# Message phase: 64-row tiled factor products and token transposes, with a part-major `tok` layout

A Trainium2 kernel in raw Bass, reviewed for correctness before it was run.

## The reference

~~~python
import numpy as np
import jax
import jax.numpy as jnp
def _softmax(x, axis=-1):
    return jax.nn.softmax(x, axis=axis)
def _gelu(x):
    return jax.nn.gelu(x, approximate=True)
def _silu(x):
    return jax.nn.silu(x)
def _sigmoid(x):
    return jax.nn.sigmoid(x)
def _layernorm(x, axis=-1, eps=1e-05):
    m = jnp.mean(x, axis=axis, keepdims=True)
    v = jnp.var(x, axis=axis, keepdims=True)
    return (x - m) / jnp.sqrt(v + eps)
def _scatter_add(tgt, idx, src, axis=0):
    return tgt.at[idx].add(src)
def _segment_sum(src, seg, n):
    return jax.ops.segment_sum(src, seg, n)
kernel_name = 'mk_hybrid_d1_jaxref_r8_ecb210'
def setup_inputs(seed: int=0):
    np.random.seed(seed)
    _w = jnp.asarray
    def _L0_attn_a_setup():
        import jax, jax.numpy as jnp
        import numpy as np
        import math
        HEADS = 16
        LN_EPS = 1e-05
        def _layernorm(x, w, b):
            mu = jnp.mean(x, axis=-1, keepdims=True)
            var = jnp.mean((x - mu) ** 2, axis=-1, keepdims=True)
            return (x - mu) * jax.lax.rsqrt(var + LN_EPS) * w + b
        key = jax.random.key(seed)
        ks = jax.random.split(key, 8)
        b, t, e = (2, 256, 128)
        s = e // HEADS
        sc = 1.0 / math.sqrt(e)
        inp = {'x': jax.random.normal(ks[0], (b, t, e), dtype=jnp.float32), 'Wk': jax.random.normal(ks[1], (e, e), dtype=jnp.float32) * sc, 'Wq': jax.random.normal(ks[2], (e, e), dtype=jnp.float32) * sc, 'Wv': jax.random.normal(ks[3], (e, e), dtype=jnp.float32) * sc, 'Wo': jax.random.normal(ks[4], (e, e), dtype=jnp.float32) * sc, 'bo': jnp.zeros((e,), dtype=jnp.float32), 'kln_w': jnp.ones((s,), dtype=jnp.float32), 'kln_b': jnp.zeros((s,), dtype=jnp.float32), 'qln_w': jnp.ones((s,), dtype=jnp.float32), 'qln_b': jnp.zeros((s,), dtype=jnp.float32)}
        return inp
    _L0_attn_a_in = _L0_attn_a_setup()
    def _L0_attn_b_setup():
        import jax, jax.numpy as jnp
        import numpy as np
        BSZ, SEQ, DZ = (4, 256, 128)
        C, R = (16, 64)
        SCALE = 0.03125
        REG_H = 1.0
        key = jax.random.key(seed)
        k1, k2, k3 = jax.random.split(key, 3)
        qz = jax.random.normal(k1, (BSZ, SEQ, DZ), dtype=jnp.float32)
        ternary_factor_u = jax.random.normal(k2, (C * R, DZ), dtype=jnp.float32) * 0.02
        ternary_factor_v = jax.random.normal(k3, (C * R, DZ), dtype=jnp.float32) * 0.02
        return {'qz': qz, 'ternary_factor_u': ternary_factor_u, 'ternary_factor_v': ternary_factor_v}
    _L0_attn_b_in = _L0_attn_b_setup()
    def _L0_ffn_setup():
        import jax, jax.numpy as jnp
        import numpy as np
        HIDDEN = 128
        INTER = 512
        NUM_EXPERTS = 8
        TOP_K = 2
        EPS = 1e-05
        def _layer_norm(x, g, b):
            m = jnp.mean(x, axis=-1, keepdims=True)
            v = jnp.mean(jnp.square(x - m), axis=-1, keepdims=True)
            return (x - m) * jax.lax.rsqrt(v + EPS) * g + b
        key = jax.random.key(seed)
        ks = jax.random.split(key, 8)
        s = 0.02
        return {'x': jax.random.normal(ks[0], (4, 256, HIDDEN), dtype=jnp.float32), 'ln1_g': jnp.ones((HIDDEN,), jnp.float32), 'ln1_b': jnp.zeros((HIDDEN,), jnp.float32), 'attn_w': jax.random.normal(ks[1], (HIDDEN, HIDDEN), jnp.float32) * s, 'ln2_g': jnp.ones((HIDDEN,), jnp.float32), 'ln2_b': jnp.zeros((HIDDEN,), jnp.float32), 'gate_w': jax.random.normal(ks[2], (NUM_EXPERTS, HIDDEN), jnp.float32) * s, 'gate_proj': jax.random.normal(ks[3], (NUM_EXPERTS, INTER, HIDDEN), jnp.float32) * s, 'up_proj': jax.random.normal(ks[4], (NUM_EXPERTS, INTER, HIDDEN), jnp.float32) * s, 'down_proj': jax.random.normal(ks[5], (NUM_EXPERTS, HIDDEN, INTER), jnp.float32) * s}
    _L0_ffn_in = _L0_ffn_setup()
    _d = {'L0_attn_a_x': _L0_attn_a_in['x'], 'L0_attn_a_Wk': _L0_attn_a_in['Wk'], 'L0_attn_a_Wq': _L0_attn_a_in['Wq'], 'L0_attn_a_Wv': _L0_attn_a_in['Wv'], 'L0_attn_a_Wo': _L0_attn_a_in['Wo'], 'L0_attn_a_bo': _L0_attn_a_in['bo'], 'L0_attn_a_kln_w': _L0_attn_a_in['kln_w'], 'L0_attn_a_kln_b': _L0_attn_a_in['kln_b'], 'L0_attn_a_qln_w': _L0_attn_a_in['qln_w'], 'L0_attn_a_qln_b': _L0_attn_a_in['qln_b'], 'L0_attn_b_ternary_factor_u': _L0_attn_b_in['ternary_factor_u'], 'L0_attn_b_ternary_factor_v': _L0_attn_b_in['ternary_factor_v'], 'L0_ffn_ln1_g': _L0_ffn_in['ln1_g'], 'L0_ffn_ln1_b': _L0_ffn_in['ln1_b'], 'L0_ffn_attn_w': _L0_ffn_in['attn_w'], 'L0_ffn_ln2_g': _L0_ffn_in['ln2_g'], 'L0_ffn_ln2_b': _L0_ffn_in['ln2_b'], 'L0_ffn_gate_w': _L0_ffn_in['gate_w'], 'L0_ffn_gate_proj': _L0_ffn_in['gate_proj'], 'L0_ffn_up_proj': _L0_ffn_in['up_proj'], 'L0_ffn_down_proj': _L0_ffn_in['down_proj']}
    _x0 = _d['L0_attn_a_x']
    _d['L0_attn_a_x'] = jax.random.normal(jax.random.fold_in(jax.random.key(seed), 1), (4, 1024, 128), dtype=_x0.dtype)
    del _x0
    return _d
def reference(L0_attn_a_x, L0_attn_a_Wk, L0_attn_a_Wq, L0_attn_a_Wv, L0_attn_a_Wo, L0_attn_a_bo, L0_attn_a_kln_w, L0_attn_a_kln_b, L0_attn_a_qln_w, L0_attn_a_qln_b, L0_attn_b_ternary_factor_u, L0_attn_b_ternary_factor_v, L0_ffn_ln1_g, L0_ffn_ln1_b, L0_ffn_attn_w, L0_ffn_ln2_g, L0_ffn_ln2_b, L0_ffn_gate_w, L0_ffn_gate_proj, L0_ffn_up_proj, L0_ffn_down_proj):
    def _L0_attn_a_ref(x, Wk, Wq, Wv, Wo, bo, kln_w, kln_b, qln_w, qln_b):
        import jax, jax.numpy as jnp
        import numpy as np
        import math
        HEADS = 16
        LN_EPS = 1e-05
        def _layernorm(x, w, b):
            mu = jnp.mean(x, axis=-1, keepdims=True)
            var = jnp.mean((x - mu) ** 2, axis=-1, keepdims=True)
            return (x - mu) * jax.lax.rsqrt(var + LN_EPS) * w + b
        b, t, e = x.shape
        h = HEADS
        s = e // h
        scale = 1.0 / math.sqrt(s)
        k = (x @ Wk).reshape(b, t, h, s)
        q = (x @ Wq).reshape(b, t, h, s)
        v = (x @ Wv).reshape(b, t, h, s)
        k = _layernorm(k, kln_w, kln_b)
        q = _layernorm(q, qln_w, qln_b)
        dot = jnp.einsum('bqhs,bkhs->bhqk', q, k) * scale
        causal = jnp.tril(jnp.ones((t, t), dtype=bool))
        dot = jnp.where(causal, dot, -jnp.inf)
        attn = jax.nn.softmax(dot, axis=-1)
        out = jnp.einsum('bhqk,bkhs->bqhs', attn, v).reshape(b, t, e)
        return out @ Wo + bo
    def _L0_attn_b_ref(qz, ternary_factor_u, ternary_factor_v):
        import jax, jax.numpy as jnp
        import numpy as np
        BSZ, SEQ, DZ = (4, 256, 128)
        C, R = (16, 64)
        SCALE = 0.03125
        REG_H = 1.0
        bsz, seq_len, _ = qz.shape
        qz_u = qz @ ternary_factor_u.T * SCALE
        qz_v = qz @ ternary_factor_v.T * SCALE
        qz_u = qz_u.reshape(bsz, seq_len, C, R).transpose(0, 2, 1, 3)
        qz_v = qz_v.reshape(bsz, seq_len, C, R).transpose(0, 2, 1, 3)
        message_F = jnp.einsum('bcsr,bctr->bcst', qz_u, qz_v)
        qh = jax.nn.sigmoid(message_F / REG_H)
        qh_v1 = jnp.einsum('bcst,bctr->bcsr', qh, qz_v)
        qh_v2 = jnp.einsum('bcst,bcsr->bctr', qh, qz_u)
        qh_v1 = qh_v1.transpose(0, 2, 1, 3).reshape(bsz, seq_len, C * R)
        qh_v2 = qh_v2.transpose(0, 2, 1, 3).reshape(bsz, seq_len, C * R)
        message_G = (qh_v1 @ ternary_factor_u + qh_v2 @ ternary_factor_v) * SCALE
        return message_G
    def _L0_ffn_ref(x, ln1_g, ln1_b, attn_w, ln2_g, ln2_b, gate_w, gate_proj, up_proj, down_proj):
        import jax, jax.numpy as jnp
        import numpy as np
        HIDDEN = 128
        INTER = 512
        NUM_EXPERTS = 8
        TOP_K = 2
        EPS = 1e-05
        def _layer_norm(x, g, b):
            m = jnp.mean(x, axis=-1, keepdims=True)
            v = jnp.mean(jnp.square(x - m), axis=-1, keepdims=True)
            return (x - m) * jax.lax.rsqrt(v + EPS) * g + b
        B, S, H = x.shape
        h = x + jnp.einsum('bsh,oh->bso', _layer_norm(x, ln1_g, ln1_b), attn_w)
        t = _layer_norm(h, ln2_g, ln2_b).reshape(-1, H)
        T = t.shape[0]
        logits = jnp.einsum('th,eh->te', t, gate_w)
        top_vals, top_idx = jax.lax.top_k(logits, TOP_K)
        rw = jax.nn.softmax(top_vals, axis=-1)
        comb = jnp.zeros((T, NUM_EXPERTS), dtype=t.dtype)
        comb = comb.at[jnp.arange(T)[:, None], top_idx].add(rw)
        out = jnp.zeros_like(t)
        for e in range(NUM_EXPERTS):
            g = jnp.einsum('th,ih->ti', t, gate_proj[e])
            u = jnp.einsum('th,ih->ti', t, up_proj[e])
            oe = jnp.einsum('ti,hi->th', jax.nn.silu(g) * u, down_proj[e])
            out = out + comb[:, e:e + 1] * oe
        return h + out.reshape(B, S, H)
    x = L0_attn_a_x
    x = x + _L0_attn_a_ref(_layernorm(x, axis=-1), L0_attn_a_Wk, L0_attn_a_Wq, L0_attn_a_Wv, L0_attn_a_Wo, L0_attn_a_bo, L0_attn_a_kln_w, L0_attn_a_kln_b, L0_attn_a_qln_w, L0_attn_a_qln_b)
    x = x + _L0_ffn_ref(_layernorm(x, axis=-1), L0_ffn_ln1_g, L0_ffn_ln1_b, L0_ffn_attn_w, L0_ffn_ln2_g, L0_ffn_ln2_b, L0_ffn_gate_w, L0_ffn_gate_proj, L0_ffn_up_proj, L0_ffn_down_proj)
    x = x + _L0_attn_b_ref(_layernorm(x, axis=-1), L0_attn_b_ternary_factor_u, L0_attn_b_ternary_factor_v)
    x = x + _L0_ffn_ref(_layernorm(x, axis=-1), L0_ffn_ln1_g, L0_ffn_ln1_b, L0_ffn_attn_w, L0_ffn_ln2_g, L0_ffn_ln2_b, L0_ffn_gate_w, L0_ffn_gate_proj, L0_ffn_up_proj, L0_ffn_down_proj)
    return x
_drawn_inputs = setup_inputs
def setup_inputs(seed=0):
    import zlib
    import numpy as np
    out = dict(_drawn_inputs(seed))
    spreads = {'L0_attn_a_bo': (0.0, 0.1),
     'L0_attn_a_kln_w': (1.0, 0.6),
     'L0_attn_a_kln_b': (0.0, 0.8),
     'L0_attn_a_qln_w': (1.0, 0.6),
     'L0_attn_a_qln_b': (0.0, 0.677),
     'L0_ffn_ln1_g': (1.0, 0.2),
     'L0_ffn_ln1_b': (0.0, 0.417),
     'L0_ffn_ln2_g': (1.0, 0.6),
     'L0_ffn_ln2_b': (0.0, 0.8)}
    factors = {'L0_attn_b_ternary_factor_u': 8.0,
     'L0_attn_b_ternary_factor_v': 8.0,
     'L0_ffn_gate_w': 8.0,
     'L0_ffn_gate_proj': 8.0,
     'L0_ffn_up_proj': 8.0,
     'L0_ffn_down_proj': 8.0}
    for name, (base, spread) in spreads.items():
        noise = np.random.default_rng([zlib.crc32(name.encode()), seed]).standard_normal(out[name].shape)
        drawn = base * np.exp(spread * noise) if base else spread * noise
        out[name] = jnp.asarray(drawn.astype(out[name].dtype))
    for name, factor in factors.items():
        out[name] = (out[name] * factor).astype(out[name].dtype)
    return out
~~~

## The kernel before

This version passed the check below.

Parts that the change does not touch are left out, as marked.

~~~python
from contextlib import ExitStack
import concourse.bass as bass
from concourse import mybir
F32 = mybir.dt.float32
F32R = mybir.dt.float32r
BF16 = mybir.dt.bfloat16
U32 = mybir.dt.uint32
I32 = mybir.dt.int32
ALU = mybir.AluOpType
ACT = mybir.ActivationFunctionType
AX = mybir.AxisListType
P = 128
BATCH, SEQ, DIM = 4, 1024, 128
TILES = SEQ // P
ALL = BATCH * TILES
HALF = 512
EPS = 1e-5
HEADS, HD = 16, 8
GROUP = 4
GROUPS = HEADS // GROUP
STACK = P // GROUP
MASKED = -1e30
CH, RANK = 16, 64
MSG_SCALE = 0.03125
EXPERTS, INTER = 8, 512
BLOCKS = INTER // P
UNITS = EXPERTS * BLOCKS
GTOK = 4
TOP = 2
UNROLL = 8
HALVES = 2
HALF_NB = -(-(TOP * ALL // HALVES + EXPERTS - 1) // UNROLL) * UNROLL
NB = HALVES * HALF_NB
AHEAD = 6
RING = 4
ROW = DIM + 2
DUMP = TOP * (ALL // HALVES) * P
# ... lines 38 to 57 left out
MOMENT_LINKS = 6
# ... lines 59 to 89 left out
def setup_phase(nc, d, k):
    with ExitStack() as ctx, ExitStack() as phase:
        def sb(name, shape, dt=F32):
            return ctx.enter_context(nc.sbuf_tensor(name, shape, dt))
        sems = []
        def sem(name):
            sems.append(ctx.enter_context(nc.semaphore(name)))
# ... lines 97 to 101 left out
        vec_rows = ctx.enter_context(nc.psum_tensor("vec_rows", [P, HALF], F32))
        small_turned = ctx.enter_context(nc.psum_tensor("small_turned", [P, HALF], F32))
        row_numbers = ctx.enter_context(nc.psum_tensor("row_numbers", [P, HALF], F32))
# ... lines 105 to 132 left out
        def _(act):
            act.wait_ge(small_full, 1)
            act.copy(k["attn_wT"][:, :], small_turned[:, 0:DIM])
            act.copy(k["gate_wT"][:, :], small_turned[:, DIM:DIM + EXPERTS]).then_inc(copied, 1)
        @block.gpsimd
        def _(pool):
            pool.memset(k["ident"][:, :], 0.0).then_inc(ident_zero, 1)
            pool.memset(k["mask"][:, :], 0.0).then_inc(ident_zero, 1)
            pool.wait_ge(ident_zero, 2)
# ... lines 142 to 156 left out
        def _(dve):
            dve.memset(ones_row[:, :], 1.0).then_inc(ones_done, 1)
            dve.wait_ge(ident_done, 1)
            dve.tensor_copy(k["ident16"][:, :], k["ident"][:, :]).then_inc(ident16_done, 1)
            dve.memset(k["v1"][:, :, :, HD + 1:STACK], 0.0)
            dve.memset(k["v1"][:, :, :, HD:HD + 1], 1.0)
# ... lines 163 to 183 left out
        def _(pe):
# ... lines 185 to 190 left out
            pe.transpose(small_turned[:, DIM:DIM + EXPERTS], small_raw[0:EXPERTS, 1, :],
                         k["ident"][0:EXPERTS, 0:EXPERTS]).then_inc(small_full, 1)
            pe.wait_ge(below_done, 1)
            pe.matmul(row_numbers[:, 0:1], k["below"][:, :], k["ones"][:, 0:1], start=True, stop=True)
# ... lines 195 to 198 left out
def attention_phase(nc, d, k):
    RINGS = 6
    HALVES_OF = 2
    HALF_T = TILES // HALVES_OF
    SCORE_UNITS, MAX_UNITS = 38, 39
    UNITS_AHEAD = 3 + TILES + 4 + MAX_UNITS + 2
    UNITS_BEFORE = UNITS_AHEAD + SCORE_UNITS + MAX_UNITS + 4 + 1
    UNITS_BATCH = GROUPS * (SCORE_UNITS + MAX_UNITS + 4 + 2 + 2) + 2 + TILES + 2 + 2
    LINKS_BATCH = 30
    with ExitStack() as ctx, ExitStack() as phase:
        def sb(name, shape, dt=F32):
            return ctx.enter_context(nc.sbuf_tensor(name, shape, dt))
        sems = []
        def sem(name):
            sems.append(ctx.enter_context(nc.semaphore(name)))
# ... lines 214 to 235 left out
        OPENING_TILES = (range(0, 2), range(2, 4), range(4, 8))
        banks = [ctx.enter_context(nc.psum_tensor(f"a_bank{i}", [P, HALF], F32)) for i in range(RINGS)]
        o_acc = ctx.enter_context(nc.psum_tensor("a_o_acc", [P, SEQ], F32))
# ... lines 239 to 268 left out
        SCORES, MAXES = list(score_units()), list(max_units())
        assert len(SCORES) == SCORE_UNITS and len(MAXES) == MAX_UNITS
        LAST_OF = [max(i for i, s in enumerate(SCORES) if s[0] == j) for j in range(TILES)]
        DIAGONAL = {max(i for i, s in enumerate(SCORES) if s[0] == j and s[3] == j * P): j for j in range(TILES)}
        FIRST_HIGH = min(i for i, s in enumerate(SCORES) if s[3] == HALF)
        MAXES_LOW = sum(1 for m in MAXES if m[0] < HALF_T)
        PLACE = (1, 3, 5, 7, 9, 11, 13, 15, 16, 17, 19, 21, 22, 23, 24, 26, 28, 30, 32, 34, 35, 36, 36, 37)
# ... lines 276 to 359 left out
        def _(sp):
# ... lines 361 to 363 left out
            def clear_sent(name):
                for rows in k["sent_rows", name]:
                    for n in range(0, HALF_NB, RING):
                        sp.dma_start(rows[n * P:(n + RING) * P, :].rearrange("(n p) e -> p n e", p=P), k["clear_rows"][:, :, :]).then_inc(rows_clear, 16)
            def spread(u, g):
                u.wait_emptied(sp, u.n)
                for h in range(GROUP):
                    rows = head_rows(h)
                    sp.dma_start(k_apart[g % 2][rows, h, :].bitcast(F32), kT[g % 2][rows, :].bitcast(F32)).then_inc(k_spread, 16)
            def group(u, g, prev, prep, follows):
                for what, n in sequence(g, prev, prep, follows):
# ... lines 375 to 394 left out
        def _(pe):
# ... lines 396 to 437 left out
            def weigh(u, b, g, j, made):
                G = GROUPS * b + g
# ... lines 440 to 530 left out
        def _(act):
# ... lines 532 to 540 left out
            def empty_z(u, tiles):
                src = u.next()
                u.wait_full(act)
                act.copy(zT[:, tiles[0] * P:(tiles[-1] + 1) * P], src[:, 0:len(tiles) * P]).then_inc(u.free(), 1)
            def projected(u, t):
                src = u.next()
                u.wait_full(act)
                act.copy(qk[:, t, :, :, :].rearrange("p a h s -> p (a h s)"), src[:, 0:2 * DIM])
                act.copy(v_next[:, t, :, :].rearrange("p h s -> p (h s)"), src[:, 2 * DIM:3 * DIM]).then_inc(u.free(), 1)
                return u.n
            def values(u, made):
                for n in made:
                    u.wait_emptied(act, n)
                act.copy(v1[:, :, :, 0:HD], v_next[:, :, :, :]).then_inc(v_ready, 1)
            def empty(u, dst):
                src = u.next()
                u.wait_full(act)
                act.copy(dst, src[:, :]).then_inc(u.free(), 1)
            def weights(u, n):
                j, h, heads, q0, q1 = SCORES[n]
# ... lines 561 to 563 left out
            def empty_out(G):
                act.wait_ge(weighed, G + 1)
                act.copy(oT[:, :], o_acc[:, :]).then_inc(o_free, 1)
            def group(u, b, g, prev, prep, follows, projects=()):
                G, ahead = GROUPS * b + g, (g + 1) % GROUPS
# ... lines 569 to 624 left out
        def _(pool):
# ... lines 626 to 628 left out
            def affine(nb, a, heads=slice(0, HEADS)):
                one = qk[:, :, a, heads, :]
                rows = [P, TILES, heads.stop - heads.start, HD]
                pool.wait_ge(rstd_ready, nb + 1)
                pool.tensor_tensor(one, one, qk_rstd[:, a, :, heads].unsqueeze(3).broadcast_to(rows), ALU.mult).then_inc(scaled_done, 1)
                for i in range(2):
                    w = k["ln_rows"][:, (2 * a + i) * HD:(2 * a + i + 1) * HD].unsqueeze(1).unsqueeze(1).broadcast_to(rows)
# ... lines 636 to 656 left out
            def group(u, b, g, prev, prep, follows, projects=()):
                G = GROUPS * b + g
# ... lines 659 to 699 left out
        def _(dve):
# ... lines 701 to 763 left out
            def maxima_unit(u, n):
                qt, h, heads, k0, k1, _, part = MAXES[n]
                src = by_head(u.next(), k1 - k0, heads)
                u.wait_full(dve)
                dve.tensor_reduce(maxima[:, qt, h:h + heads, part], src, AX.X, ALU.max).then_inc(u.free(), 1)
                return u.n
            def shift(u, link, g, n, made):
# ... lines 771 to 867 left out
def moe_phase(nc, d, k, name, first_time, out_dram=None):
    GROUPS_ALL = ALL // GTOK
    HALF_GROUPS = GROUPS_ALL // HALVES
    COLS = GTOK * DIM
    DOWNS = EXPERTS
    CHUNKS = 3 * EXPERTS
    RAWS = 12
    FACTOR_PARTS = CH * DIM // HALF
    HALF_TILES = ALL // HALVES
    FLAT = HALF_TILES * EXPERTS
    SENT = TOP * HALF_TILES
    LEAD = 6
    HALF_STEPS = HALF_NB // UNROLL
    with ExitStack() as ctx, ExitStack() as phase:
        def sb(n, shape, dt=F32):
            return ctx.enter_context(nc.sbuf_tensor(f"{name}_{n}", shape, dt))
        sems = []
        def sem(n):
            sems.append(ctx.enter_context(nc.semaphore(f"{name}_{n}")))
            return sems[-1]
        def pair(n):
            return [ctx.enter_context(nc.psum_tensor(f"{name}_{n}{i}", [P, HALF], F32)) for i in range(2)]
        LAST = ALL - TILES
# ... lines 891 to 921 left out
        t_turn, y_ps = (ctx.enter_context(nc.psum_tensor(f"{name}_{n}", [P, HALF], F32)) for n in ("t_turn", "y_ps"))
# ... lines 923 to 980 left out
        def _(sp):
# ... lines 982 to 998 left out
            def bring_back(a):
# ... lines 1000 to 1003 left out
                for g in range(HALF_GROUPS):
                    sp.dma_start(landing[a][:, g * TOP * COLS:(g + 1) * TOP * COLS].rearrange("p (t n e) -> p t n e", n=TOP, e=DIM),
                                 rows[:, g * GTOK:(g + 1) * GTOK, :, :]).then_inc(landed[a * HALF_GROUPS + g], 16)
            sp.wait_ge(sent[0], 16 * SENT)
            for n in range(UNROLL):
# ... lines 1009 to 1015 left out
            if first_time:
                sp.wait_ge(weight_full, CHUNKS)
                for rows, src in ((slice(0, RANK), "u"), (slice(RANK, P), "v")):
                    sp.dma_start(factors[rows], d[src].rearrange("(c r) z -> r c z", r=RANK)).then_inc(factors_in, 16)
            body(crossing, [0 if i + AHEAD < UNROLL else 1 for i in range(UNROLL)])
            body(crossing + 1, [1] * UNROLL)
# ... lines 1022 to 1027 left out
            def store(g):
                rows = out_dram.rearrange("b (n p) e -> p (b n) e", p=P)
                x = k["x"][:, :].rearrange("p (n e) -> p n e", e=DIM)
                sp.wait_ge(token_done, GTOK * (g + 1))
                sp.dma_start(rows[:, g * GTOK:(g + 1) * GTOK, :], x[:, g * GTOK:(g + 1) * GTOK, :]).then_inc(out_stored, 16)
            if out_dram is not None:
                for g in groups(0):
# ... lines 1035 to 1041 left out
        def _(pe):
# ... lines 1043 to 1100 left out
            def turn_rows(b):
                pe.wait_ge(loaded[b[1] % UNROLL], 16 * (b[0] + b[1] // UNROLL + 1))
                pe.transpose(t_turn[:, 0:P], t_rows[b[1] % UNROLL][:, 0:DIM], k["ident"][:, :]).then_inc(t_turned, 1)
            def products(to, w, e, i):
                cols = ds(e * INTER, INTER)
                pe.matmul(to[:, :], t_lo[i][:, :], w_hi[w][:, cols], start=True, stop=False)
# ... lines 1107 to 1165 left out
        def _(act):
# ... lines 1167 to 1177 left out
            def weight_high(c):
                _, mat, cols = chunk(c)
                act.wait_ge(weight_full, c + 1)
                if mat == 2:
                    act.copy(w_down[:, cols], out[c % 2][:, :]).then_inc(down_taken, 1)
                else:
                    act.copy(w_hi[mat][:, cols], out[c % 2][:, :]).then_inc(weight_hi, 1)
            def head(a, turn_no):
                if turn_no:
# ... lines 1187 to 1213 left out
            def high_rows(b, fresh):
                act.wait_ge(t32_ready, number(b) + 1)
                if not fresh:
                    act.wait_ge(up_full, number(b) - 1)
                act.copy(t_hi[b[1] % 2][:, :], t32[b[1] % 2][:, :]).then_inc(t_hi_ready, 1)
            def copy_turned(b, fresh):
                p = b[1] % 2
                act.wait_ge(inner_turned, number(b) + 1)
                if not fresh:
                    act.wait_ge(y_full, number(b) - 1)
                act.copy(innerT[p][:, :], inner_turn[p][:, :]).then_inc(innerT_ready[p], 1)
            def body(it, first):
                for i in range(UNROLL):
# ... lines 1227 to 1244 left out
        def _(pool):
# ... lines 1246 to 1278 left out
            for n in range(HALF_NB):
# ... lines 1280 to 1282 left out
                if n % 4 == 3 and n // 4 < GROUPS_ALL:
                    cols = slice(n // 4 * COLS, (n // 4 + 1) * COLS)
                    pool.tensor_tensor(k["x"][:, cols], k["x"][:, cols], h[:, cols], ALU.add).then_inc(x_summed, 1)
            for n in range(HALF_NB, NB):
                scatter(n)
        @block.vector
        def _(dve):
# ... lines 1290 to 1301 left out
            def weight_low(c):
                e, mat, cols = chunk(c)
                dve.wait_ge(weight_hi, c - DOWNS + 1)
                dve.tensor_tensor(w_lo[mat][:, cols], out[c % 2][:, :], w_hi[mat][:, cols].bitcast(F32), ALU.subtract).then_inc(weight_free, 1)
            def first_head(a):
                for i, g in enumerate(groups(a)):
# ... lines 1308 to 1324 left out
            def second_head(a):
                for i, g in enumerate(groups(a)):
                    for t in range(GTOK):
                        at, mine = g * GTOK + t, i * GTOK + t
                        ins = dve.tensor_scalar(norm_all[:, at, 0:DIM], h[:, at * DIM:(at + 1) * DIM], mean2[:, mine:mine + 1],
                                                rstd2[:, mine:mine + 1], ALU.subtract, ALU.mult)
                    ins.then_inc(norm_kept, 1)
                for i, g in enumerate(groups(a)):
                    if not a and i == 1:
                        dve.wait_ge(dev_ready, 1)
# ... lines 1335 to 1350 left out
            def route(a):
# ... lines 1352 to 1380 left out
                link(dve.scalar_tensor_tensor(out=place[:, :, :], in0=firsts[:, :].unsqueeze(1).broadcast_to([P, HALF_TILES, EXPERTS]),
                                              scalar=float(P), in1=place[:, :, :], op0=ALU.mult, op1=ALU.add))
                for n, one in enumerate((ours, others)):
                    link(dve.tensor_tensor(dst[:, :, :], one, place[:, :, :], ALU.mult))
                    link(dve.tensor_reduce(row_of32[:, n, mine], dst[:, :, :], AX.X, ALU.add))
# ... lines 1386 to 1470 left out
        phase.close()
        clear_semaphores(nc, sems)
def message_phase(nc, k):
    PAIRS = TILES // 2
    SIDE = TILES // 2
    MOVES = 16
    CHANNELS = BATCH * CH
    LATE = ALL // HALVES
    GROUPS_LATE = (ALL - LATE) // GTOK
    ADDING = {(0, 0): 0, (0, 1): 1, (0, CH - 1): 2, (1, 0): 3}
    with ExitStack() as ctx, ExitStack() as phase:
        def sb(n, shape, dt=F32):
            return ctx.enter_context(nc.sbuf_tensor(f"m_{n}", shape, dt))
        sems = []
        def sem(n):
            sems.append(ctx.enter_context(nc.semaphore(f"m_{n}")))
            return sems[-1]
        def ps(n, width):
            return ctx.enter_context(nc.psum_tensor(f"m_{n}", [P, width], F32))
        mean, spread, work, dev, rstd = (sb(n, [P, ALL]) for n in ("mean", "spread", "work", "dev", "rstd"))
        swapped_uv = sb("swapped_uv", [P, CH * DIM])
        z = sb("z", [P, TILES, DIM])
        zT_hi, zT_lo = sb("zT_hi", [P, SEQ], F32R), sb("zT_lo", [P, SEQ], F32R)
        w_hi, w_lo = ([sb(f"{n}{i}", [P, P], F32R) for i in range(2)] for n in ("w_hi", "w_lo"))
        uv32 = sb("uv32", [P, SEQ])
        own, swapped_uv_st = ([sb(f"{n}{i}", [P, 2, SEQ], F32R) for i in range(2)] for n in ("own", "swap"))
        (own_hi, own_lo), (swap_hi, swap_lo) = ([[t[:, a, :] for t in both] for a in range(2)] for both in (own, swapped_uv_st))
        tok = [sb(f"tok{i}", [P, TILES, 2, RANK]) for i in range(2)]
        sig = [[sb(f"sig{i}{s}", [P, SEQ]) for s in range(2)] for i in range(2)]
        turned = [sb(f"turned{g}", [P, 4, 4, 8, STACK]) for g in range(2)]
        sigT = [sb(f"sigT{g}", [P, 4, 4, 8, STACK]) for g in range(2)]
        v1T_hi, v1T_lo, v2T_hi, v2T_lo = (sb(n, [P, HALF], F32R) for n in ("v1T_hi", "v1T_lo", "v2T_hi", "v2T_lo"))
        fin_w = sb("fin_w", [P, 2, DIM])
        fin_hi, fin_lo = sb("fin_hi", [P, 2, DIM], F32R), sb("fin_lo", [P, 2, DIM], F32R)
        msgT = sb("msgT", [P, SEQ])
        landing = [sb(f"landing{i}", [P, GTOK, TOP, DIM]) for i in range(2)]
        f_ps = [ps(f"f_ps{s}", SEQ) for s in range(2)]
        v2_ps, v1_ps = ps("v2_ps", HALF), ps("v1_ps", HALF)
        unit = [ps(f"unit{i}", HALF) for i in range(2)]
        link_sem, var_ready, dev_ready, z_ready, z_full, zT_high, zT_ready = (
            sem(n) for n in ("link", "var_ready", "dev_ready", "z_ready", "z_full", "zT_high", "zT_ready"))
        w_high, w_ready, uv_full, uv_taken, lo_ready, tok_full, tok_taken = (
            sem(n) for n in ("w_high", "w_ready", "uv_full", "uv_taken", "lo_ready", "tok_full", "tok_taken"))
        f_full, sig_ready, p2_done, turn_ready, p1_done = (
            sem(n) for n in ("f_full", "sig_ready", "p2_done", "turn_ready", "p1_done"))
        v2_taken, v1_taken, fin_w_ready, fin_full, msg_added, msg_full, x_added = (
            sem(n) for n in ("v2_taken", "v1_taken", "fin_w_ready", "fin_full", "msg_added", "msg_full", "x_added"))
        factors_swapped, v2_high, v1_high, fin_copied, fin_high = (
            sem(n) for n in ("factors_swapped", "v2_high", "v1_high", "fin_copied", "fin_high"))
        first_added, token_done = sem("first_added"), sem("token_done")
        half_stats, half_var, half_dev = (sem(n) for n in ("half_stats", "half_var", "half_dev"))
        landed = [sem(f"landed{i}") for i in range(2)]
        scattered = k["scattered", "f1"]
        sems.extend(scattered)
        swapped = [sem(f"swapped{i}") for i in range(2)]
# ... lines 1526 to 1529 left out
        def natural(tile):
            return tile.rearrange("p (q s a) -> p q s a", q=2, a=STACK)
        def tile_of(tile, st):
            return tile[:, st * P:(st + 1) * P]
        def channels(eng, body):
# ... lines 1535 to 1542 left out
        def first(n):
            return isinstance(n, int) and n == 0
        def final(n):
            return isinstance(n, int) and n == CHANNELS - 1
        def at(c, number):
            return isinstance(c, int) and c == number
        @block.sync
        def _(sp):
            for to, of in ((slice(0, RANK), slice(RANK, P)), (slice(RANK, P), slice(0, RANK))):
                sp.dma_start(swapped_uv[to, :], k["uv"][of, :]).then_inc(factors_swapped, 16)
            def swap(m, p):
                sp.wait_ge(lo_ready, m + 1)
                dst, src = swapped_uv_st[p], own[p]
                sp.dma_start(dst[0:RANK, :, :].bitcast(F32), src[RANK:P, :, :].bitcast(F32)).then_inc(swapped[p], 16)
                sp.dma_start(dst[RANK:P, :, HALF:SEQ].bitcast(F32), src[0:RANK, :, HALF:SEQ].bitcast(F32)).then_inc(swapped[p], 16)
            def shuffle(n, g, groups):
                for i in groups:
# ... lines 1560 to 1562 left out
            def bring_back(g):
                rows = k["back_rows"][1][0:TOP * LATE * P, :].rearrange("(t p n) e -> p t n e", p=P, n=TOP)
                sp.dma_start(landing[g % 2][:, :, :, :], rows[:, g * GTOK:(g + 1) * GTOK, :, :]).then_inc(landed[g % 2], 16)
            swap(0, 0)
            for s in scattered:
# ... lines 1568 to 1570 left out
            def body(b, c, n, p):
                if b == 0 and at(c, CH - 2):
                    sp.wait_ge(token_done, 2 * GTOK)
                    for g in range(2, GROUPS_LATE):
                        bring_back(g)
                sp.wait_ge(turn_ready, 8 * n + 4)
                shuffle(n, 0, range(2))
                if not final(n):
                    swap(n + 1, 1 - p)
                shuffle(n, 0, range(2, 4))
                sp.wait_ge(turn_ready, 8 * n + 8)
                shuffle(n, 1, range(4))
            channels(sp, body)
        @block.tensor
        def _(pe):
            def turn_z(b):
                for i in range(2):
                    if b:
                        pe.wait_ge(msg_added, 2 * (b * CH - 3) + i + 1)
                    pe.wait_ge(z_ready, 2 * b + i + 1)
                    for t in range(4):
                        mm = pe.transpose(unit[i][:, t * P:(t + 1) * P], z[:, 4 * i + t, :], k["ident"][:, :])
                    mm.then_inc(z_full, 1)
            def factors(m, p, b, c):
                pe.wait_ge(w_ready, m + 1)
                if at(c, 0):
                    pe.wait_ge(zT_ready, 2 * b + 2)
                for i in range(2):
                    if not (isinstance(m, int) and m < 3):
                        pe.wait_ge(msg_added, 2 * (m - 3) + i + 1)
                    cols = slice(i * HALF, (i + 1) * HALF)
                    pe.matmul(unit[i][:, :], w_lo[p][:, :], zT_hi[:, cols], start=True, stop=False)
                    pe.matmul(unit[i][:, :], w_hi[p][:, :], zT_hi[:, cols], start=False, stop=False)
                    pe.matmul(unit[i][:, :], w_hi[p][:, :], zT_lo[:, cols], start=False, stop=True).then_inc(uv_full, 1)
            def by_token(m):
                pe.wait_ge(uv_taken, 2 * m + 2)
                for i in range(2):
                    for t in range(4):
                        mm = pe.transpose(unit[i][:, t * P:(t + 1) * P], tile_of(uv32[:, :], 4 * i + t), k["ident"][:, :])
                    mm.then_inc(tok_full, 1)
            def forces(n, j, p):
                if j == 0:
                    pe.wait_ge(swapped[p], 16 * (n - p) + 32)
                if not (first(n) and j == 0):
                    pe.wait_ge(sig_ready, 8 * n + 2 * j)
                for lhs, rhs, start, stop in ((0, 1, True, False), (1, 1, False, False), (1, 0, False, True)):
                    for h in range(2):
                        cols = slice(h * HALF, (h + 1) * HALF)
                        for s in range(2):
                            rows = slice(s * RANK, (s + 1) * RANK)
                            u, v = ((own_lo, own_hi), (swap_lo, swap_hi))[s][lhs][p], ((swap_lo, swap_hi), (own_lo, own_hi))[s][rhs][p]
                            mm = pe.matmul(f_ps[s][:, cols], tile_of(u[rows, :], j + s * SIDE), v[rows, cols], start=start, stop=stop)
                mm.then_inc(f_full, 1)
            def onto_targets(n, j, p):
                if j == 0:
                    pe.wait_ge(tok_taken, 2 * n + 2)
                    if not first(n):
                        pe.wait_ge(v2_taken, n)
                pe.wait_ge(sig_ready, 8 * n + 2 * j + 2)
                for s in range(2):
                    for h in range(2):
                        mm = pe.matmul(v2_ps[h * RANK:(h + 1) * RANK, :], tok[p][:, j + s * SIDE, 0, :],
                                       sig[j % 2][s][:, h * HALF:(h + 1) * HALF], start=(j == 0 and s == 0), stop=(j == PAIRS - 1 and s == 1))
                mm.then_inc(p2_done, 1)
            def onto_sources(n, g, p):
                pe.wait_ge(shuffled[g], 256 * n + 256)
                if not (first(n) and g == 0):
                    pe.wait_ge(v1_taken, 2 * n + g)
                for jj in range(TILES):
                    for h in range(2):
                        mm = pe.matmul(v1_ps[h * RANK:(h + 1) * RANK, g * 2 * P:(g + 1) * 2 * P], tok[p][:, jj, 1, :],
                                       sigT[g][:, :, 2 * h:2 * h + 2, jj, :].rearrange("p i s a -> p s i a"), start=(jj == 0), stop=(jj == TILES - 1))
                mm.then_inc(p1_done, 1)
            def message(n, taken, count):
                pe.wait_ge(v1_taken, 2 * n + 2)
                pe.wait_ge(v2_taken, n + 1)
                pe.wait_ge(fin_w_ready, n + 1)
                for i in range(2):
                    pe.wait_ge(taken, count + i)
                for part, w, src in ((0, fin_lo, v1T_hi), (0, fin_hi, v1T_hi), (0, fin_hi, v1T_lo),
                                     (1, fin_lo, v2T_hi), (1, fin_hi, v2T_hi), (1, fin_hi, v2T_lo)):
                    for s in range(2):
                        rows = slice(s * RANK, (s + 1) * RANK)
                        last = part == 1 and src is v2T_lo
                        mm = pe.matmul(unit[s][:, :], w[rows, part ^ s, :], src[rows, :], start=(part == 0 and w is fin_lo), stop=last)
                        if last:
                            mm.then_inc(fin_full, 1)
            def turn_message(b):
                pe.wait_ge(msg_added, 2 * (b + 1) * CH)
                for i in range(2):
                    if b + 1 < BATCH:
                        pe.wait_ge(uv_taken, 2 * ((b + 1) * CH + 2) + i + 1)
                    for t in range(4):
                        mm = pe.transpose(unit[i][:, t * P:(t + 1) * P], msgT[:, (4 * i + t) * P:(4 * i + t + 1) * P], k["ident"][:, :])
                    mm.then_inc(msg_full, 1)
            turn_z(0)
            factors(0, 0, 0, 0)
            by_token(0)
            def body(b, c, n, p):
# ... lines 1670 to 1675 left out
                if not final(n):
                    factors(n + 1, 1 - p, b + (1 if at(c, CH - 1) else 0), (c + 1) % CH if isinstance(c, int) else c + 1)
                forces(n, 2, p)
                onto_targets(n, 1, p)
# ... lines 1680 to 1688 left out
                if not first(n):
                    if final(n):
                        message(n - 1, msg_added, 2 * (n - 2) + 1)
                    else:
                        message(n - 1, tok_taken, 2 * (n + 1) + 1)
                if at(c, CH - 2) and b + 1 < BATCH:
                    turn_z(b + 1)
            channels(pe, body)
            onto_targets(CHANNELS - 1, 3, 1)
            for g in range(2):
                onto_sources(CHANNELS - 1, g, 1)
            message(CHANNELS - 1, msg_added, 2 * (CHANNELS - 2) + 1)
            turn_message(BATCH - 1)
        @block.scalar
        def _(act):
            def deviation(i):
                mine = slice(i * LATE, (i + 1) * LATE)
                act.wait_ge(var_ready, i + 1)
                act.activation(dev[:, mine], spread[:, mine], ACT.Sqrt).then_inc(dev_ready, 1)
            deviation(0)
            def high_z(b):
                for i in range(2):
                    act.wait_ge(z_full, 2 * b + i + 1)
                    act.copy(permuted(zT_hi[:, :], i), natural(unit[i][:, :])).then_inc(zT_high, 1)
            def empty_factors(m, p):
                if not first(m):
                    act.wait_ge(lo_ready, m)
                for i in range(2):
                    cols = slice(i * HALF, (i + 1) * HALF)
                    act.wait_ge(uv_full, 2 * m + i + 1)
                    act.copy(uv32[:, cols], unit[i][:, :])
                    act.copy(own_hi[p][:, cols], unit[i][:, :]).then_inc(uv_taken, 1)
            def empty_tokens(m, p):
                for i in range(2):
                    act.wait_ge(tok_full, 2 * m + i + 1)
                    act.copy(tok[p][:, 4 * i:4 * i + 4, :, :].rearrange("p t a r -> p (t a r)"), unit[i][:, :]).then_inc(tok_taken, 1)
            def sigmoids(n, j):
                act.wait_ge(f_full, 4 * n + j + 1)
                if not (first(n) and j < 2):
                    act.wait_ge(p2_done, 4 * n + j - 1)
                    act.wait_ge(turn_ready, 8 * n + 2 * j - 2)
                for s in range(2):
                    act.activation(sig[j % 2][s][:, :], f_ps[s][:, :], ACT.Sigmoid).then_inc(sig_ready, 1)
            def high_targets(n):
                act.wait_ge(p2_done, 4 * n + 4)
                if not first(n):
                    act.wait_ge(fin_full, 2 * n)
                act.copy(v2T_hi[:, :], v2_ps[:, :]).then_inc(v2_high, 1)
            def high_sources(n, g):
                act.wait_ge(p1_done, 2 * n + g + 1)
                cols = slice(g * 2 * P, (g + 1) * 2 * P)
                act.copy(v1T_hi[:, cols], v1_ps[:, cols]).then_inc(v1_high, 1)
            high_z(0)
            empty_factors(0, 0)
            empty_tokens(0, 0)
            def body(b, c, n, p):
                if b == 1 and at(c, CH - 2):
                    deviation(1)
                sigmoids(n, 0)
                if not first(n):
                    high_targets(n - 1)
                    high_sources(n - 1, 0)
                sigmoids(n, 1)
# ... lines 1752 to 1768 left out
        def _(pool):
            def low_factors(m, p):
                pool.wait_ge(uv_taken, 2 * m + 2)
                pool.tensor_tensor(own_lo[p][:, :], uv32[:, :], own_hi[p][:, :].bitcast(F32), ALU.subtract).then_inc(lo_ready, 1)
            def message_weights(n, c):
                if not first(n):
# ... lines 1775 to 1783 left out
            def body(b, c, n, p):
                if not first(n):
                    message_weights(n - 1, (c - 1) % CH if isinstance(c, int) else c - 1)
                if not final(n):
                    low_factors(n + 1, 1 - p)
# ... lines 1789 to 1791 left out
        def _(dve):
# ... lines 1793 to 1830 left out
            def low_z(b):
                for i in range(2):
                    dve.wait_ge(zT_high, 2 * b + i + 1)
                    dve.tensor_tensor(permuted(zT_lo[:, :], i), natural(unit[i][:, :]), permuted(zT_hi[:, :].bitcast(F32), i),
                                      ALU.subtract).then_inc(zT_ready, 1)
            def weights(m, c, p):
                if not (isinstance(m, int) and m < 2):
                    dve.wait_ge(uv_full, 2 * m - 2)
                src = k["uvT"][:, ds(c * P, P)]
                dve.tensor_scalar(w_hi[p][:, :], src, 1.0, None, ALU.mult).then_inc(w_high, 1)
                dve.wait_ge(w_high, m + 1)
                dve.tensor_tensor(w_lo[p][:, :], src, w_hi[p][:, :].bitcast(F32), ALU.subtract).then_inc(w_ready, 1)
            def turn(n, j, s):
                g, q = j // 2, 2 * s + j % 2
# ... lines 1845 to 1848 left out
            def empty_targets(n):
                dve.wait_ge(v2_high, n + 1)
                dve.tensor_tensor(v2T_lo[:, :], v2_ps[:, :], v2T_hi[:, :].bitcast(F32), ALU.subtract).then_inc(v2_taken, 1)
            def empty_sources(n, g):
                dve.wait_ge(v1_high, 2 * n + g + 1)
                cols = slice(g * 2 * P, (g + 1) * 2 * P)
                dve.tensor_tensor(v1T_lo[:, cols], v1_ps[:, cols], v1T_hi[:, cols].bitcast(F32), ALU.subtract).then_inc(v1_taken, 1)
            def add_message(n, fresh):
                for i in range(2):
                    mine = msgT[:, :].rearrange("p (q s a) -> p s q a", q=4, a=STACK)[:, i * SIDE:(i + 1) * SIDE, :, :]
                    more = unit[i][:, :].rearrange("p (s q a) -> p s q a", s=SIDE, a=STACK)
                    dve.wait_ge(fin_full, 2 * n + i + 1)
                    if fresh:
                        ins = dve.tensor_copy(mine, more)
                    else:
                        dve.wait_ge(msg_added, 2 * n)
                        ins = dve.tensor_tensor(mine, mine, more, ALU.add)
                    ins.then_inc(msg_added, 1)
            def add_to_x(b):
                for i in range(2):
                    dve.wait_ge(msg_full, 2 * b + i + 1)
                    x4 = k["x"][:, b * TILES * DIM + i * HALF:b * TILES * DIM + (i + 1) * HALF]
                    dve.tensor_tensor(x4, x4, unit[i][:, :], ALU.add).then_inc(x_added, 1)
                if b == BATCH - 1:
                    return
# ... lines 1874 to 1882 left out
            def body(b, c, n, p):
# ... lines 1884 to 1886 left out
                turn(n, 0, 1)
                late = ADDING.get((b, c)) if isinstance(c, int) else None
                if late is not None:
                    add_experts(late, 0)
# ... lines 1891 to 1927 left out
def hybrid_kernel(nc, d, out):
    def allocate(ctx, k, shapes):
        for name, (shape, dt) in shapes.items():
            k[name] = ctx.enter_context(nc.sbuf_tensor(name, shape, dt))
    k = {"back_rows": [nc.dram_tensor(f"back_rows{i}", (DUMP + RING * TOP * P, DIM), F32, kind="Internal").ap() for i in range(HALVES)]}
    for name in ("f1", "f2"):
        k["sent_rows", name] = [nc.dram_tensor(f"{name}_sent_rows{i}", (HALF_NB * P, ROW), F32, kind="Internal").ap() for i in range(HALVES)]
    with ExitStack() as whole:
        for name in ("f1", "f2"):
            k["sent", name] = [whole.enter_context(nc.semaphore(f"{name}_sent{i}")) for i in range(HALVES)]
            k["scattered", name] = [whole.enter_context(nc.semaphore(f"{name}_scattered{i}")) for i in range(RING)]
# ... lines 1939 to 1960 left out
_INS = {'x': 'L0_attn_a_x', 'Wk': 'L0_attn_a_Wk', 'Wq': 'L0_attn_a_Wq', 'Wv': 'L0_attn_a_Wv', 'Wo': 'L0_attn_a_Wo',
# ... lines 1962 to 1966 left out
def kernel(**inputs):
# ... lines 1968 to 1973 left out
    for short, name in _INS.items():
        a = _np.ascontiguousarray(inputs[name])
        arrays[f"in_{name}_dram"] = a
        aps[short] = nc.dram_tensor(f"in_{name}_dram", a.shape, _mybir.dt.from_np(a.dtype), kind="ExternalInput").ap()
    out = nc.dram_tensor("out_0_dram", (BATCH, SEQ, DIM), F32, kind="ExternalOutput").ap()
# ... lines 1979 to 1982 left out
~~~

## The change

The change splits the 128-row contraction in `factors` into two 64-row halves. The two halves of the TensorEngine array can then work side by side, each accumulating into a different `unit` bank and swapping banks half way. `by_token` likewise turns the u rows and the v rows of `uv32` separately, on row halves 0 and 1, sending u to `unit[0]` and v to `unit[1]`. `tok` becomes `[P, 2, TILES, RANK]` so that each bank empties into one contiguous block, and both readers of `tok` index the new order.

~~~diff
--- before.py
+++ after.py
@@ -1494,9 +1494,9 @@
         w_hi, w_lo = ([sb(f"{n}{i}", [P, P], F32R) for i in range(2)] for n in ("w_hi", "w_lo"))
         uv32 = sb("uv32", [P, SEQ])
         own, swapped_uv_st = ([sb(f"{n}{i}", [P, 2, SEQ], F32R) for i in range(2)] for n in ("own", "swap"))
         (own_hi, own_lo), (swap_hi, swap_lo) = ([[t[:, a, :] for t in both] for a in range(2)] for both in (own, swapped_uv_st))
-        tok = [sb(f"tok{i}", [P, TILES, 2, RANK]) for i in range(2)]
+        tok = [sb(f"tok{i}", [P, 2, TILES, RANK]) for i in range(2)]
         sig = [[sb(f"sig{i}{s}", [P, SEQ]) for s in range(2)] for i in range(2)]
         turned = [sb(f"turned{g}", [P, 4, 4, 8, STACK]) for g in range(2)]
         sigT = [sb(f"sigT{g}", [P, 4, 4, 8, STACK]) for g in range(2)]
         v1T_hi, v1T_lo, v2T_hi, v2T_lo = (sb(n, [P, HALF], F32R) for n in ("v1T_hi", "v1T_lo", "v2T_hi", "v2T_lo"))
@@ -1594,21 +1594,32 @@
             def factors(m, p, b, c):
                 pe.wait_ge(w_ready, m + 1)
                 if at(c, 0):
                     pe.wait_ge(zT_ready, 2 * b + 2)
-                for i in range(2):
-                    if not (isinstance(m, int) and m < 3):
-                        pe.wait_ge(msg_added, 2 * (m - 3) + i + 1)
-                    cols = slice(i * HALF, (i + 1) * HALF)
-                    pe.matmul(unit[i][:, :], w_lo[p][:, :], zT_hi[:, cols], start=True, stop=False)
-                    pe.matmul(unit[i][:, :], w_hi[p][:, :], zT_hi[:, cols], start=False, stop=False)
-                    pe.matmul(unit[i][:, :], w_hi[p][:, :], zT_lo[:, cols], start=False, stop=True).then_inc(uv_full, 1)
+                if not (isinstance(m, int) and m < 3):
+                    pe.wait_ge(msg_added, 2 * (m - 3) + 2)
+                passes = ((w_lo, zT_hi), (w_hi, zT_hi), (w_hi, zT_lo))
+                for cross in (1, 0):
+                    for n, (w, zs) in enumerate(passes):
+                        for s in range(2):
+                            rows, i = slice(s * P // 2, (s + 1) * P // 2), s ^ cross
+                            last = not cross and n == len(passes) - 1
+                            mm = pe.matmul(unit[i][:, :], w[p][rows, :], zs[rows, i * HALF:(i + 1) * HALF],
+                                           start=(cross == 1 and n == 0), stop=last)
+                            if last:
+                                mm.then_inc(uv_full, 1)
             def by_token(m):
                 pe.wait_ge(uv_taken, 2 * m + 2)
-                for i in range(2):
-                    for t in range(4):
-                        mm = pe.transpose(unit[i][:, t * P:(t + 1) * P], tile_of(uv32[:, :], 4 * i + t), k["ident"][:, :])
-                    mm.then_inc(tok_full, 1)
+                for t in range(TILES):
+                    for a in range(2):
+                        rows = slice(a * RANK, (a + 1) * RANK)
+                        to, part = unit[a][:, t * RANK:(t + 1) * RANK], tile_of(uv32[rows, :], t)
+                        if t:
+                            mm = pe.transpose(to, part, k["ident"][rows, rows])
+                        else:
+                            mm = pe.matmul(to, part, k["ident"][rows, rows], start=True, stop=True)
+                        if t == TILES - 1:
+                            mm.then_inc(tok_full, 1)
             def forces(n, j, p):
                 if j == 0:
                     pe.wait_ge(swapped[p], 16 * (n - p) + 32)
                 if not (first(n) and j == 0):
@@ -1628,18 +1639,18 @@
                         pe.wait_ge(v2_taken, n)
                 pe.wait_ge(sig_ready, 8 * n + 2 * j + 2)
                 for s in range(2):
                     for h in range(2):
-                        mm = pe.matmul(v2_ps[h * RANK:(h + 1) * RANK, :], tok[p][:, j + s * SIDE, 0, :],
+                        mm = pe.matmul(v2_ps[h * RANK:(h + 1) * RANK, :], tok[p][:, 0, j + s * SIDE, :],
                                        sig[j % 2][s][:, h * HALF:(h + 1) * HALF], start=(j == 0 and s == 0), stop=(j == PAIRS - 1 and s == 1))
                 mm.then_inc(p2_done, 1)
             def onto_sources(n, g, p):
                 pe.wait_ge(shuffled[g], 256 * n + 256)
                 if not (first(n) and g == 0):
                     pe.wait_ge(v1_taken, 2 * n + g)
                 for jj in range(TILES):
                     for h in range(2):
-                        mm = pe.matmul(v1_ps[h * RANK:(h + 1) * RANK, g * 2 * P:(g + 1) * 2 * P], tok[p][:, jj, 1, :],
+                        mm = pe.matmul(v1_ps[h * RANK:(h + 1) * RANK, g * 2 * P:(g + 1) * 2 * P], tok[p][:, 1, jj, :],
                                        sigT[g][:, :, 2 * h:2 * h + 2, jj, :].rearrange("p i s a -> p s i a"), start=(jj == 0), stop=(jj == TILES - 1))
                 mm.then_inc(p1_done, 1)
             def message(n, taken, count):
                 pe.wait_ge(v1_taken, 2 * n + 2)
@@ -1720,9 +1731,9 @@
                     act.copy(own_hi[p][:, cols], unit[i][:, :]).then_inc(uv_taken, 1)
             def empty_tokens(m, p):
                 for i in range(2):
                     act.wait_ge(tok_full, 2 * m + i + 1)
-                    act.copy(tok[p][:, 4 * i:4 * i + 4, :, :].rearrange("p t a r -> p (t a r)"), unit[i][:, :]).then_inc(tok_taken, 1)
+                    act.copy(tok[p][:, i, :, :].rearrange("p t r -> p (t r)"), unit[i][:, :]).then_inc(tok_taken, 1)
             def sigmoids(n, j):
                 act.wait_ge(f_full, 4 * n + j + 1)
                 if not (first(n) and j < 2):
                     act.wait_ge(p2_done, 4 * n + j - 1)
~~~

## The check

The check is the build for the chip, then a run in the instruction-level simulator with its race detector on. The run must end, and the outputs must be finite and agree with the reference within bounds. The ways it can end:

A. it passes
B. a data race: two accesses to the same memory (SBUF, PSUM or DRAM) that nothing orders, a PSUM bank conflict among them
C. a semaphore race: a wait that different increments can meet, or an increment or clear that is not ordered with a wait and can change what the wait sees
D. deadlock or hang: instructions wait on each other for ever, whether the build finds the cycle, the simulator stops, or the run times out
E. NaN or inf turns up in an output or on the way
F. wrong values: finite, but they differ from the reference by more than the check allows
G. a read of memory that was never written or still holds another tile's data, or an access out of bounds
H. the build refuses the kernel: no space, an operand or instruction that the hardware rules do not allow, or a check of the builder such as low-precision accumulation
I. the chip stops the program with an error

## The review, before the run

**Row tiles sharing a bank (`factors`).** The issue order, as row half → bank, is:
- `cross` = 1: (0→`unit[1]`, 1→`unit[0]`) three times.
- `cross` = 0: (0→`unit[0]`, 1→`unit[1]`) three times.

Inside each `cross`, neighbouring matmuls use different banks. At the seam, the third pass of half 1 into `unit[0]` is followed at once by half 0 into `unit[0]`, with no wait between.

The Trainium skill ("PSUM — Partial Sum Buffer") says that writes from different row tiles into one bank and quadrant at the same time collide. It also says that matmuls start and complete in program order. The other half of the seam is better placed: half 1 into `unit[1]` must queue behind half 1 into `unit[0]`, which ends no earlier than half 0's last write to `unit[1]`. The `unit[0]` seam has no such argument. The earlier `forces` and `message` always send half s to its own bank, so they do not show whether the check objects. This place deserves the least trust.

**Accumulation.** `start=(cross == 1 and n == 0)` is the first write to each bank: s=0 opens `unit[1]`, s=1 opens `unit[0]`. Each bank then takes five more matmuls without start, six in all: two row halves times three hi/lo passes. The sum equals the old K=128 product apart from rounding order. One group is open per bank.

**`uv_full`.** Two increments per call, `unit[0]` first and then `unit[1]`, which matches `act.wait_ge(uv_full, 2 * m + i + 1)`. At the first increment only `unit[1]` is still being written, so ACT's read of `unit[0]` is in another bank. `dve.wait_ge(uv_full, 2 * m - 2)` still means that all twelve matmuls of m-2 have finished with `w_hi[p]` and `w_lo[p]`.

**Reuse of `unit` by `factors`.** The first write now goes to `unit[1]`, so the wait is raised to `2 * (m - 3) + 2`, both halves of `add_message(m-3)`. For m=3 the value is 2. That message precedes `factors(m)` on the PE, and DVE adds both halves in one loop, so no new cycle appears. For m<3 the `tok_taken` wait in `onto_targets` or the `zT_ready` wait covers it. A new batch keeps `zT_ready, 2 * b + 2`.

**`by_token`.** `uv_taken, 2 * m + 2` covers both banks and both halves of `uv32` before the first write. Shapes are `[64,128]` data, a `[64,64]` diagonal block of `ident` and a `[128,64]` output. For a=1 the data and the identity both start at partition 64. Eight tiles of 64 columns fill the 512-column bank exactly. Half a writes only `unit[a]`, so the seam problem does not arise. The t=0 matmul with `start=True` clears the bits and multiplies by one; later tiles overwrite other columns, so no stale sum remains.

**`tok_full` and `tok_taken`.** Two increments at t=7, a=0 then a=1. ACT's i=0 copy reads a finished `unit[0]`. Its i=1 wait, 2m+2, still covers every PE read of `uv32` before the next `empty_factors`. `message` waits for both `tok_taken` values, so neither bank is overwritten early.

**Layout.** Column `t * RANK + r` of `unit[a]` lands in `tok[p][:, a, t, r]`. Targets read part 0 at `j + s * SIDE` and sources read part 1 at `jj`, the same values as before. The buffer size is unchanged and every element is written.

**Reuse of `tok[p]`.** Both readers wait for both halves or stand ahead of `by_token` in PE order. The whole-function order is unchanged.

**Build.** `forces` already issues F32R `[64,128]` by `[64,512]` at partition 64. Plain F32 at row 64 is new in the code shown, but no stated rule forbids it. A partial-row F32 transpose already exists in setup with `EXPERTS` rows.

**Numerics.** Only the fp32 summation order changes.

Every semaphore count and layout closes. What stays open is whether the check treats the one adjacent same-bank pair as a conflict or as ordered PE accumulation. The latter is somewhat likelier.

Chances: A 54%, B 30%, C 1%, D 2%, E 1%, F 4%, G 2%, H 5%, I 1%.

Forecast: A.

## The result

The version failed with a data race.

~~~text
PsumBankConflict: PSUM bank conflict (core 0): PE WRITE(m_unit0) and the earlier PE WRITE(m_unit0) both use PSUM bank 6, partitions 0-31, and nothing orders them: the earlier instruction is PE instruction #4922 and engine PE is only synchronized with PE instructions through #4916. PSUM collision: two Tensor Engine matmuls from different row tiles (stationary operands at SBUF partitions 64 and 0, tiling mode 64x128) write the same PSUM bank quadrant (partitions 0-127 and 0-127) without ordering. The PE array runs different row tiles of one tiling mode concurrently; on trn2 this is NRT error 1004 (PSUM_COLLISION) at 4 or more fp32 columns per matmul and silently wrong sums at 1-2 columns. Order the two with a semaphore wait, or put them on different banks. (neuron-cc's scheduler fences such pairs, in a pass concourse does not run; Tile serializes the accesses to each PSUM bank.)
Prior Instruction I-14606 :  PE Matmult out=[dt.float32@m_unit0_set:[[512, 128], [1, 512]]] in=[dt.float32r@m_zT_lo_set+65536:[[1024, 64], [1, 512]], dt.float32r@m_w_hi0_set+8192:[[128, 64], [1, 128]]] start_tensor_calc=False stop_tensor_calc=False tile_size=(64, 128) tile_position=(64, 0) 
Current Instruction I-14607 :  PE Matmult out=[dt.float32@m_unit0_set:[[512, 128], [1, 512]]] in=[dt.float32r@m_zT_hi_set:[[1024, 64], [1, 512]], dt.float32r@m_w_lo0_set:[[128, 64], [1, 128]]] start_tensor_calc=False stop_tensor_calc=False tile_size=(64, 128) tile_position=(0, 0) 
~~~

## The repair

A later version passed the same check. Against the failing version:

~~~diff
--- before.py
+++ after.py
@@ -1589,30 +1589,25 @@
                         pe.wait_ge(msg_added, 2 * (b * CH - 3) + i + 1)
                     pe.wait_ge(z_ready, 2 * b + i + 1)
                     for t in range(4):
                         mm = pe.transpose(unit[i][:, t * P:(t + 1) * P], z[:, 4 * i + t, :], k["ident"][:, :])
                     mm.then_inc(z_full, 1)
             def factors(m, p, b, c):
                 pe.wait_ge(w_ready, m + 1)
                 if at(c, 0):
                     pe.wait_ge(zT_ready, 2 * b + 2)
-                if not (isinstance(m, int) and m < 3):
-                    pe.wait_ge(msg_added, 2 * (m - 3) + 2)
-                passes = ((w_lo, zT_hi), (w_hi, zT_hi), (w_hi, zT_lo))
-                for cross in (1, 0):
-                    for n, (w, zs) in enumerate(passes):
-                        for s in range(2):
-                            rows, i = slice(s * P // 2, (s + 1) * P // 2), s ^ cross
-                            last = not cross and n == len(passes) - 1
-                            mm = pe.matmul(unit[i][:, :], w[p][rows, :], zs[rows, i * HALF:(i + 1) * HALF],
-                                           start=(cross == 1 and n == 0), stop=last)
-                            if last:
-                                mm.then_inc(uv_full, 1)
+                for i in range(2):
+                    if not (isinstance(m, int) and m < 3):
+                        pe.wait_ge(msg_added, 2 * (m - 3) + i + 1)
+                    cols = slice(i * HALF, (i + 1) * HALF)
+                    pe.matmul(unit[i][:, :], w_lo[p][:, :], zT_hi[:, cols], start=True, stop=False)
+                    pe.matmul(unit[i][:, :], w_hi[p][:, :], zT_hi[:, cols], start=False, stop=False)
+                    pe.matmul(unit[i][:, :], w_hi[p][:, :], zT_lo[:, cols], start=False, stop=True).then_inc(uv_full, 1)
             def by_token(m):
                 pe.wait_ge(uv_taken, 2 * m + 2)
                 for t in range(TILES):
                     for a in range(2):
                         rows = slice(a * RANK, (a + 1) * RANK)
                         to, part = unit[a][:, t * RANK:(t + 1) * RANK], tile_of(uv32[rows, :], t)
                         if t:
                             mm = pe.transpose(to, part, k["ident"][rows, rows])
                         else:
~~~

## Why

The fault is in `factors`, in the bank choice `i = s ^ cross` under `for cross in (1, 0):`. Row half `s` is one row tile of the array: partitions 0 to 63 or 64 to 127. With `cross` = 1, row half 1 writes `unit[0]`. With `cross` = 0, row half 0 writes `unit[0]`. Nothing stands between the two values of `cross`, so two row tiles write one bank with no ordering.

Counted in issue order, the twelve matmuls of one call are:

- 1 to 6 (`cross` = 1): half 0 to `unit[1]` and half 1 to `unit[0]`, three times in turn.
- 7 to 12 (`cross` = 0): half 0 to `unit[0]` and half 1 to `unit[1]`, three times in turn.

Matmul 6 is `cross` = 1, n = 2, s = 1. It takes `w_hi` and `zT_lo` at partition 64 and goes to `unit[0]`, neither starting nor stopping the group. Matmul 7 is `cross` = 0, n = 0, s = 0. It takes `w_lo` and `zT_hi` at partition 0 and also goes to `unit[0]`.

That is the reported pair. The prior instruction reads `m_zT_lo_set+65536` and `m_w_hi0_set+8192` with `tile_position=(64, 0)`. The current one reads `m_zT_hi_set` and `m_w_lo0_set` with `tile_position=(0, 0)`. Both write `m_unit0_set`, 512 columns on 128 partitions. The message gives the missing order as numbers: the earlier write is PE instruction #4922, and PE is synchronized with itself only through #4916. The names `m_w_hi0` and `m_w_lo0` show p = 0; the text does not say which call of `factors` it was.

Program order on PE does not count as an order between row tiles of one tiling mode. The waits at the top of `factors` order the call after earlier work. They say nothing about the seam inside the call.

`unit[1]` has the same shape: half 0 writes it in matmuls 1, 3 and 5, half 1 in 8, 10 and 12, with no wait between. The run stopped at the `unit[0]` pair, so whether the check would also report `unit[1]` is not settled.

The repair restores the loop `for i in range(2):` with full `w_lo[p][:, :]` and `zT_hi[:, cols]`. Each matmul again contracts all 128 rows. No matmul in `factors` is a 64-row tile any more, so no two row tiles meet in a bank. This removes the colliding accesses and does not merely hide them from the check. It gives up the row tiling in `factors`. The return to `msg_added, 2 * (m - 3) + i + 1` follows from the old bank order and is not the cure.

The repair leaves the rest of the change as it was: the row-tiled `by_token`, the `[P, 2, TILES, RANK]` layout of `tok`, both of its readers and `empty_tokens`. The repaired version passed, so none of these caused the failure. `by_token` is also row-tiled, but half `a` writes only `unit[a]`. `message` and `forces` keep the same pairing.

Another repair would keep the row tiles and make the last `cross` = 1 matmuls raise a semaphore that PE awaits before `cross` = 0. That follows the tool's advice and is not run. Four separate banks would not fit as the phase stands. `f_ps` takes four banks, `v2_ps` and `v1_ps` one each and `unit` two, which is all eight.

## On a chip

Very likely harmful on a chip: the Trainium skill ("PSUM — Partial Sum Buffer") reports that two TensorE writes from different row tiles of one tiling mode into one bank and quadrant raise error 1004 at four or more fp32 columns, and each matmul here writes 512. This kernel was not run on a chip, so whether this pair overlaps in time there is not shown.

## The review in hindsight

The review found the exact pair, stated the collision rule and called the seam the place that "deserves the least trust", yet it chose A with B at 30%. The step that went wrong is the close: "whether the check treats the one adjacent same-bank pair as a conflict or as ordered PE accumulation. The latter is somewhat likelier."

That assumed that matmuls starting and completing in program order could stand for the missing wait. The review had already written that "The `unit[0]` seam has no such argument". The Trainium skill ("TensorE: Matmul & The Clock Gate") has matmuls on different row groups starting about 4 ns apart and running together. Starting in order therefore does not keep two 512-column streams apart. The PSUM rule puts the synchronization on software, and no wait or semaphore stands between the two `cross` trips.

The review also noted that `forces` and `message` always send half s to its own bank. It used this only to say that they leave the check's view open. It could have counted the departure from that pairing as evidence against the change.

Its reading of the `tok_full` and `tok_taken` counts, the `by_token` layout and the F32 operands at row 64 agrees with the repaired version, which keeps those parts of `by_token` and `tok` and passed.

## What to carry to other kernels

When a contraction is split over row tiles, list for every PSUM bank which row tile writes it. If two different row tiles of one tiling mode write one bank and quadrant, look for a semaphore wait or an explicit drain between them, since PE program order does not serve as one. Keeping one row tile per bank, as `by_token` does, passed without a wait. Be most wary where the code swaps banks between tiles so that partial sums add up in place.
